# A change to a kernel

A Trainium2 kernel in raw Bass. Each change is traced through the code before it is run; then its result is given, and at the end why.

## The inputs

The reference program's inputs, by name, type and shape:

~~~text
L0_attn_x: float32 [8, 256, 128]
L0_attn_W_in: float32 [256, 128]
L0_attn_W_conv: float32 [128, 1, 4]
L0_attn_b_conv: float32 [128]
L0_attn_W_xproj: float32 [32, 128]
L0_attn_W_dt: float32 [128, 128]
L0_attn_b_dt: float32 [128]
L0_attn_A_log: float32 [128, 16]
L0_attn_ln_gamma: float32 [128]
L0_attn_ln_beta: float32 [128]
L0_attn_W_out: float32 [128, 128]
L0_attn_b_out: float32 [128]
L0_ffn_gate_w: float32 [8, 128]
L0_ffn_gate_up_w: float32 [8, 1024, 128]
L0_ffn_down_w: float32 [8, 128, 512]
~~~

## The kernel

This version passes the check below. Parts that the changes do not touch are left out, as marked.

~~~python
from contextlib import ExitStack
import concourse.bass as bass
from concourse import mybir
ALU = mybir.AluOpType
ACT = mybir.ActivationFunctionType
AX = mybir.AxisListType
F32 = mybir.dt.float32
F32R = mybir.dt.float32r
BF16 = mybir.dt.bfloat16
I32 = mybir.dt.int32
I16 = mybir.dt.int16
U32 = mybir.dt.uint32
P = 128
B, L, D = 8, 256, 128
T = B * L
C = T // P
GROUPS, GC = 4, C // 4
GT = GC * P
E, F, TOPK = 8, 512, 2
FC = F // P
J = TOPK * C
NT = (T * TOPK - E) // P + E
RING = 6
UNROLL = 6
HEAD, TAIL = 7, 2
LOOPS = (NT - TAIL - HEAD) // UNROLL
TURN_AHEAD, TURN_H_AFTER, DOWN_AFTER = 2, 1, 2
assert TURN_AHEAD <= TAIL and DOWN_AFTER <= HEAD
PUT_AFTER = RING + TURN_AHEAD + DOWN_AFTER
PER_SLOT = tuple(len(range(r, NT, RING)) for r in range(RING))
HALVES = slice(0, F // 2), slice(F // 2, F)
GATE_AND_UP = slice(0, F), slice(F, 2 * F)
GU = 2 * F
WCOLS = GU + FC * D
N = 16
TAPS = 4
PAD = TAPS
BLEN = L + PAD
EPS = 1e-5
BC_PARTS = 3
BCR = BC_PARTS * 2 * N
IN_BANK, Z_BANK, DECAY_BANK = 2, 4, 4
DT_BANK, BC_BANK = (6, 6, 6, 0), (7, 7, 7, 1)
Y_AFTER = 3
Y_BANK = (0, 1, 7, 6)
TURN_BANK = (0, 0, 0)
LGT_BANK = 7
LOGITS_BANK = (2, 2, 4, 4)
EARLY_EXPERTS = 5
PE_EXPERTS = 4
FIRST_ON_ACT = 3
START_BANK = 7
ACT_GROUPS = 2
DVE_DELTAS = 3
X_BANK, GATE_BANK, UP_BANK, HT_BANK, RESULT_BANK = 0, (1, 3), (2, 6), 7, (4, 5)
SETUP_BANK = 3, 1, 7
SPLIT_BANK = 5, 6
SPARE_BANK = 1
B_LAG, C_LAG = 5, 4
K_IOTA, K_TRI, K_CENTRE, K_IDENT = 0, P, 2 * P, 3 * P
K_TILE = 4 * P
K_BLOCK = K_TILE + NT
K_P = K_BLOCK + J
K_SEL = K_P + 1
K_COLS = K_SEL + 2 * N
V_BCONV, V_BDT, V_GAMMA, V_BETA, V_CONV = 0, 1, 2, 3, 4
V_ALOG = V_CONV + TAPS
V_COLS = V_ALOG + N
M_INX, M_INZ, M_DT, M_OUT, M_BOUT, M_BC = 0, D, 2 * D, 3 * D, 4 * D, 5 * D
M_GATE = M_BC + BCR
M_COLS = M_GATE + E
assert GU == 2 * FC * D
assert HEAD + LOOPS * UNROLL == NT - TAIL and UNROLL % RING == 0 and UNROLL % 6 == 0
def past(value):
    return not isinstance(value, int) or value > 0
def tile_steps(engine, step):
    for i in range(HEAD):
        step(i, i % UNROLL, lambda k: (i + k) // RING)
    with engine.Fori(0, LOOPS) as m:
        for u in range(UNROLL):
            step(m * UNROLL + (HEAD + u), (HEAD + u) % UNROLL,
                 lambda k: m * (UNROLL // RING) + (HEAD + u + k) // RING)
    for i in range(NT - TAIL, NT):
        step(i, i % UNROLL, lambda k: (i + k) // RING)
def within(t):
    return not isinstance(t, int) or t < NT
def macaron_block(nc, x_in, experts_in, consts_in, vectors_in, mats_in, out):
    with ExitStack() as ctx:
        def sb(name, shape, dt=F32):
            return ctx.enter_context(nc.sbuf_tensor(name, shape, dt))
        def sem(name):
            return ctx.enter_context(nc.semaphore(name))
        xn_dram = [nc.dram_tensor(f"xn_rows_{l}", (T, D), F32).ap() for l in range(2)]
        y_dram = [nc.dram_tensor(f"expert_rows_{l}", (TOPK * T, D), F32).ap() for l in range(2)]
        ps = ctx.enter_context(nc.psum_tensor("ps", [P, 8, 512], F32))
        consts = sb("consts", [P, K_COLS])
        vectors = sb("vectors", [P, V_COLS])
        mats = sb("mats", [P, M_COLS])
        ident = consts[:, K_IDENT:K_IDENT + P]
        tri_b = sb("tri_b", [P, P], BF16)
        ones_b = sb("ones_b", [P, P], BF16)
# ... lines 102 to 142 left out
        slot = sb("slot", [P, C, E])
# ... lines 144 to 146 left out
        JP = J // GROUPS
        iota_x = sb("iota_x", [P, P, JP], BF16)
        tile_x = sb("tile_x", [P, NT, JP], BF16)
        block_b = sb("block_b", [P, J], BF16)
        at_row, at_tile = 0, GROUPS * JP * P // 2
        at_ids = at_tile + J * NT // 2
        in_row = shared[:, at_row:at_tile].bitcast(BF16).rearrange("p (a r j) -> p a r j", a=GROUPS, j=JP)
        in_tile = shared[:, at_tile:at_ids].bitcast(BF16).rearrange("p (g t j) -> p g t j", g=GROUPS, t=NT)
        ids_rhs = shared[:, at_ids:at_ids + J * NT].bitcast(BF16).rearrange(
            "p (v g t j) -> p v g t j", v=2, g=GROUPS, t=NT)
        put_f = sb("put_f", [P, NT])
        put_i = sb("put_i", [P, NT], I32)
        get_i = sb("get_i", [P, NT], I32)
        le_end = sb("le_end", [P, NT, E])
        exp_f = sb("exp_f", [P, NT])
        weights_i = sb("weights_i", [P, NT], I32)
        xg = sb("xg", [P, RING, D])
        xT_hi = sb("xT_hi", [P, 3, P], F32R)
        xT_lo = sb("xT_lo", [P, 3, P], F32R)
        hidden = sb("hidden", [P, 4, F])
        gelu, hact = hidden[:, 0:2], hidden[:, 2:4]
        hT = sb("hT", [P, 3, F])
        ysb = sb("ysb", [P, RING, D])
        ids = sb("ids", [P, NT])
        gate = sb("gate", [P, T])
        ybuf = [rows.rearrange("p (k c d) -> p k c d", k=TOPK, c=GC) for rows in
                [ring_space[:, i * TOPK * GT:(i + 1) * TOPK * GT] for i in range(3)] + [gate[:, 0:TOPK * GT]]]
        delta = xn[:].rearrange("p c d -> p (c d)")
        hc = shared[:, 0:4 * GT].rearrange("p (r t) -> p r t", r=4)
        silu = shared[:, 4 * GT:6 * GT].rearrange("p (r t) -> p r t", r=2)
        soft = shared[:, 0:4 * GT]
        c_row = shared[:, 4 * GT:8 * GT].rearrange("p (r t) -> p r t", r=4)
        bc = sb("bc", [P, T], BF16)
        bc_rest = hidden[0:2 * 2 * N, 2, :]
        rings = ring_space[:, 0:6 * GT].rearrange("p (r t) -> p r t", r=6)
        lgT = shared[0:E, 4 * GT:6 * GT].rearrange("p (r t) -> p r t", r=2)
        out_scaled = shared[:, 0:4 * GT].rearrange("p (q t) -> p q t", q=GROUPS)
        bx, hs = [rings[:, 0], rings[:, 1], gelu[:, 0], gelu[:, 1]], rings[:, 2:6]
        consts_in_s, vectors_in_s, mats_in_s = sem("consts_loaded"), sem("vectors_loaded"), sem("mats_loaded")
        x_loaded = [sem(f"x_loaded_{g}") for g in range(GROUPS)]
# ... lines 187 to 203 left out
        index_ready = sem("index_ready")
        gathered = [sem(f"gathered_{r}") for r in range(RING)]
        scattered = [sem(f"scattered_{r}") for r in range(RING)]
        x_turned, xT_hi_done, xT_ready = sem("x_turned"), sem("xT_hi_done"), sem("xT_ready")
        gate_done, gelu_done = sem("gate_done"), sem("gelu_done")
        up_done, hact_done = sem("up_done"), sem("hact_done")
        h_turned, hT_ready = sem("h_turned"), sem("hT_ready")
        down_done, y_ready = sem("down_done"), sem("y_ready")
        y_loaded = [sem(f"y_loaded_{g}") for g in range(GROUPS)]
        y_scaled = [sem("y_scaled_by_act"), sem("y_scaled_by_pool")]
        x_moved = sem("x_moved")
        xz_done, silu_done, gate_ready = sem("xz_done"), sem("silu_done"), sem("gate_ready")
        proj_done, abs_done, exp_done, log_done = sem("proj_done"), sem("abs_done"), sem("exp_done"), sem("log_done")
        pos_done = sem("pos_done")
        dg_ready, bc_hi_done, bc_rest_done, bc_mid_done, bc_ready = (
            sem("dg_ready"), sem("bc_hi_done"), sem("bc_rest_done"), sem("bc_mid_done"), sem("bc_ready"))
        cb_added, decay_padded, delta_ready = sem("cb_added"), sem("decay_padded"), sem("delta_ready")
        pool_delta_ready, pool_dg_ready = sem("pool_delta_ready"), sem("pool_dg_ready")
        b_spread, c_spread, c_copied, decay_ready = sem("b_spread"), sem("c_spread"), sem("c_copied"), sem("decay_ready")
        bx_ready, h_ready, hc_ready, hc_summed = sem("bx_ready"), sem("h_ready"), sem("hc_ready"), sem("hc_summed")
        yT_ready, y_turned, out_done, out_added = sem("yT_ready"), sem("y_turned"), sem("out_done"), sem("out_added")
        out_scaled_s = sem("out_scaled")
        yvar_ready, yrstd_ready = sem("yvar_ready"), sem("yrstd_ready")
        stored = sem("stored")
        def spread(ap, axis, shape):
            return ap.unsqueeze(axis).to_broadcast(shape)
        def batch_pair(q):
            return xnT[:, 2 * q:2 * q + 2, PAD:BLEN]
        def y_bank(q):
            if isinstance(q, int):
                return ps[:, 7 - q % 2, :]
            return ps[:, bass.ds(q + 5, 1), :].rearrange("p o t -> p (o t)")
        def grp(g):
            return slice(g * GC, (g + 1) * GC)
        def wait_normalised(engine, s, g):
            if s == 0 and g >= FIRST_ON_ACT:
                engine.wait_ge(xn_last_ready, g - FIRST_ON_ACT + 1)
            elif s == 2 and g >= ACT_GROUPS:
                engine.wait_ge(xn_last_ready, GROUPS - FIRST_ON_ACT + g - ACT_GROUPS + 1)
            else:
                engine.wait_ge(xn_ready, (0, FIRST_ON_ACT, FIRST_ON_ACT + GROUPS)[s] + g + 1)
        block = ctx.enter_context(nc.Block())
        @block.sync
        def _(sp):
# ... lines 248 to 254 left out
            for l in range(2):
# ... lines 256 to 260 left out
                if l == 0:
# ... lines 262 to 264 left out
                    sp.dma_start(vectors[:], vectors_in).then_inc(vectors_in_s, 16)
                for r in range(RING):
                    sp.wait_ge(scattered[r], 16 * (l + 1) * PER_SLOT[r])
                for g in range(GROUPS):
# ... lines 269 to 275 left out
        def _(pool):
            order = [0]
            def chain(ins):
                order[0] += 1
                ins.then_inc(pool_order, 1)
                pool.wait_ge(pool_order, order[0])
# ... lines 282 to 286 left out
            def rsqrt(s, g):
                v = grp(g)
                pool.wait_ge(var_ready, s * GROUPS + g + 1)
                pool.tensor_tensor(rstd[:, v], var_e[:, v], neg_half[:, v], ALU.pow).then_inc(rstd_ready, 1)
            def rsqrt_y(g):
                v = grp(g)
                pool.wait_ge(yvar_ready, g + 1)
                pool.tensor_tensor(yrstd[:, v], var_y[:, v], neg_half[:, v], ALU.pow).then_inc(yrstd_ready, 1)
            def ffn(l):
                t0 = l * NT
                def get(t):
                    r = t % RING
                    if t >= RING:
                        pool.wait_ge(x_turned, t0 + t - RING + 1)
                    pool.indirect_dma_start(
                        out=xg[:, r, :], out_offset=None, in_=xn_dram[l],
                        in_offset=bass.IndirectOffsetOnAxis(ap=get_i[:, t:t + 1].bitcast(U32), axis=0),
                        bounds_check=T - 1, oob_is_err=False).then_inc(gathered[r], 16)
                def put(t):
                    pool.wait_ge(y_ready, t0 + t + 1)
                    pool.indirect_dma_start(
                        out=y_dram[l], in_=ysb[:, t % RING, :], in_offset=None,
                        out_offset=bass.IndirectOffsetOnAxis(ap=put_i[:, t:t + 1].bitcast(U32), axis=0),
                        bounds_check=TOPK * T - 1, oob_is_err=False).then_inc(scattered[t % RING], 16)
                pool.wait_ge(index_ready, l + 1)
                for g in range(GROUPS):
                    pool.wait_ge(xn_stored[g], 16 * (l + 1))
                for t in range(RING):
                    get(t)
                for t in range(RING, NT + PUT_AFTER):
                    if t < NT:
                        get(t)
                    if t >= PUT_AFTER:
                        put(t - PUT_AFTER)
            def scale_experts(l, g):
                pool.wait_ge(y_loaded[g], 16 * TOPK * (l + 1))
                pool.tensor_tensor(ybuf[g][:, 1], ybuf[g][:, 1],
                                   spread(half_w[:, 1, grp(g)], 2, [P, GC, D]), ALU.mult).then_inc(y_scaled[1], 1)
            def mamba():
                scale_experts(0, 0)
                scale_experts(0, 1)
                rsqrt(1, 0)
                scale_experts(0, 2)
                rsqrt(1, 1)
                scale_experts(0, 3)
                rsqrt(1, 2)
                rsqrt(1, 3)
                pool.wait_ge(setup_copied, 3)
                pool.wait_ge(xn_ready, FIRST_ON_ACT + GROUPS)
                pool.tensor_tensor(x[:], x[:], spread(out_c[:], 1, [P, C, D]), ALU.add).then_inc(cb_added, 1)
                pool.wait_ge(cb_added, 1)
                for q in range(DVE_DELTAS, GROUPS):
                    cols = slice(q * GT, (q + 1) * GT)
                    pool.wait_ge(log_done, q + 1)
                    pool.wait_ge(pos_done, q + 1)
                    pool.tensor_tensor(delta[:, cols], delta[:, cols], soft[:, cols], ALU.add
                                       ).then_inc(pool_delta_ready, 1)
                    pool.wait_ge(pool_delta_ready, q - DVE_DELTAS + 1)
                    pool.tensor_tensor(gate[:, cols], gate[:, cols], delta[:, cols], ALU.mult).then_inc(pool_dg_ready, 1)
                    pool.wait_ge(pool_dg_ready, q - DVE_DELTAS + 1)
                def step(k, n, ring_new):
                    pool.wait_ge(h_ready, k + 1)
                    pool.wait_ge(c_copied, k + 1)
                    if not ring_new:
                        pool.wait_ge(hc_summed, k - 3)
                    pool.tensor_tensor(hc[:, n % 4, :], hs[:, n % 4, :], c_row[:, n % 4, :],
                                       ALU.mult).then_inc(hc_ready, 1)
                for n in range(N):
                    step(n, n, n < 4)
                with pool.Fori(1, GROUPS) as q:
                    for n in range(N):
                        step(q * N + n, n, False)
            pool.wait_ge(consts_in_s, 16)
            pool.tensor_scalar(minus_ident[:], ident, -1.0, None, ALU.mult).then_inc(minus_ident_ready, 1)
            for g in range(GROUPS):
                rsqrt(0, g)
# ... lines 363 to 372 left out
        def _(act):
            def copy_turned(s, g):
                act.wait_ge(xn_turned, s * GROUPS + g + 1)
                nc.scalar.copy(batch_pair(g), ps[:, TURN_BANK[s] + g % 2, :].rearrange("p (b t) -> p b t", b=2)
                               ).then_inc(xnT_ready, 1)
            order = [0]
            def normalise(s, g):
                act.wait_ge(shift_ready, (FIRST_ON_ACT if s else 0) + g + 1)
                if s:
                    act.wait_ge(xn_stored[g], 16)
                for c in range(g * GC, (g + 1) * GC):
                    i = nc.scalar.activation(xn[:, c, :], x[:, c, :], ACT.Identity, bias=shift[:, c:c + 1],
                                             scale=rstd[:, c:c + 1])
                i.then_inc(xn_ready, 1)
            def copy_logits(g):
                act.wait_ge(lgT_ready, g + 1)
                if g >= 2:
                    act.wait_ge(logits_ready, GROUPS + g - 1)
                nc.scalar.copy(lgT[:, g % 2, :], ps[0:E, LGT_BANK, :]).then_inc(lgT_copied, 1)
            def scale_output(q):
                act.wait_ge(yrstd_ready, q + 1)
                act.wait_ge(out_done, q + 1)
                for c in range(GC):
                    i = nc.scalar.activation(out_scaled[:, q, c * P:(c + 1) * P], ps[:, 2 + q, c * P:(c + 1) * P],
                                             ACT.Copy, scale=yrstd[:, q * GC + c:q * GC + c + 1])
                i.then_inc(out_scaled_s, 1)
            def scale_experts(l, g):
                act.wait_ge(y_loaded[g], 16 * TOPK * (l + 1))
                for c in range(GC):
                    i = nc.scalar.activation(ybuf[g][:, 0, c, :], ybuf[g][:, 0, c, :], ACT.Copy,
                                             scale=half_w[:, 0, g * GC + c:g * GC + c + 1])
                i.then_inc(y_scaled[0], 1)
            def load_table(function, i):
                nc.scalar.activation(table_use[:, i:i + 1], consts[:, 0:1], function)
            def row_ids(l):
                act.wait_ge(in_tile_ready, l + 1)
                nc.scalar.activation(ids_rhs[:, 1], in_tile[:], ACT.Copy, scale=consts[:, K_P:K_P + 1]).then_inc(rows_ready, 1)
            def second_weight(l):
                act.wait_ge(ldiff_ready, l + 1)
                nc.scalar.activation(e2[:], ldiff[:], ACT.Exp).then_inc(e2_ready, 1)
            def ffn(l):
                t0 = l * NT
                def x_hi(t, slot):
                    act.wait_ge(x_turned, t0 + t + 1)
                    if past(t0 + t - 2):
                        act.wait_ge(up_done, t0 + t - 2)
                    nc.scalar.copy(xT_hi[:, slot % 3, :], ps[:, X_BANK, 0:P]).then_inc(xT_hi_done, 1)
                def act_gelu(t, slot):
                    act.wait_ge(gate_done, t0 + t + 1)
                    if past(t0 + t - 1):
                        act.wait_ge(hact_done, 2 * (t0 + t - 1))
                    for half in HALVES:
                        nc.scalar.activation(gelu[:, slot % 2, half], ps[:, GATE_BANK[slot % 2], half], ACT.Gelu
                                             ).then_inc(gelu_done, 1)
                def hT_copy(t, slot):
                    act.wait_ge(h_turned, t0 + t + 1)
                    if past(t0 + t - 2):
                        act.wait_ge(down_done, t0 + t - 2)
                    nc.scalar.copy(hT[:, slot % 3, :], ps[:, HT_BANK, :]).then_inc(hT_ready, 1)
                def step(i, slot, rounds):
                    act_gelu(i, slot)
                    if past(i - TURN_H_AFTER + 1):
                        hT_copy(i - TURN_H_AFTER, slot - TURN_H_AFTER)
                    if within(i + TURN_AHEAD):
                        x_hi(i + TURN_AHEAD, slot + TURN_AHEAD)
                for t in range(TURN_AHEAD):
                    x_hi(t, t)
                tile_steps(act, step)
                for t in range(NT - TURN_H_AFTER, NT):
                    hT_copy(t, t % UNROLL)
            def mamba():
                def input_silu(q):
                    act.wait_ge(xz_done, q + 1)
                    if q >= 2:
                        act.wait_ge(gate_ready, q - 1)
                    nc.scalar.activation(silu[:, q % 2, :], ps[:, IN_BANK + q % 2, :], ACT.Silu,
                                         bias=vectors[:, V_BCONV:V_BCONV + 1]).then_inc(silu_done, 1)
                def split_bc(q):
                    cols = slice(q * GT, (q + 1) * GT)
                    act.wait_ge(proj_done, q + 1)
                    if q < GROUPS - 1:
                        nc.scalar.copy(bc[0:BCR, cols], ps[0:BCR, BC_BANK[q], :]).then_inc(bc_hi_done, 1)
                    nc.scalar.activation(soft[:, cols], ps[:, DT_BANK[q], :], ACT.Abs,
                                         bias=vectors[:, V_BDT:V_BDT + 1]).then_inc(abs_done, 1)
                    if q < GROUPS - 1:
                        act.wait_ge(bc_rest_done, q + 1)
                        nc.scalar.copy(bc[0:2 * 2 * N, cols], bc_rest).then_inc(bc_mid_done, 1)
                def exp_minus(cols, groups):
                    act.wait_ge(abs_done, groups)
                    nc.scalar.activation(soft[:, cols], soft[:, cols], ACT.Exp, scale=-1.0).then_inc(exp_done, 1)
                load_table(ACT.Silu, 0)
                act.wait_ge(setup_mm, 1)
                nc.scalar.copy(conv_w[:].rearrange("p a b -> p (a b)"), ps[:, SETUP_BANK[0], :]).then_inc(setup_copied, 1)
                act.wait_ge(setup_mm, 2)
                nc.scalar.copy(out_w[:], ps[:, SETUP_BANK[1], 0:P]).then_inc(setup_copied, 1)
                for g in range(3):
                    scale_experts(0, g)
# ... lines 470 to 487 left out
                def decay(q, n):
                    from_delta = delta[:, bass.ds(q * GT, GT)].rearrange("p (b t) -> p b t", b=2)[:, :, 1:L]
                    to = ps[:, DECAY_BANK + n % 2, :].rearrange("p (b t) -> p b t", b=2)[:, :, 1:L]
                    nc.scalar.activation(to, from_delta, ACT.Exp, scale=neg_a[:, n:n + 1]).then_inc(decay_ready, 1)
                def copy_c(k, n, first, ring_new):
                    act.wait_ge(c_spread, k + 1)
                    if not ring_new:
                        act.wait_ge(hc_ready, k - 3)
                    if not first:
                        act.wait_ge(h_ready, k)
                    nc.scalar.copy(c_row[:, n % 4, :], ps[:, 2 + n % 2, :]).then_inc(c_copied, 1)
                act.wait_ge(decay_padded, 1)
                act.wait_ge(delta_ready, 1)
# ... lines 501 to 507 left out
                with act.Fori(1, GROUPS - 1) as q:
                    for n in range(N):
                        copy_c(q * N + n, n, False, False)
                        decay(q + (n + 1) // N, (n + 1) % N)
                for n in range(N):
                    copy_c((GROUPS - 1) * N + n, n, False, False)
                    if n + 1 < N:
                        decay(GROUPS - 1, n + 1)
            def hi_part(e):
                act.wait_ge(w_loaded[e], 16)
                nc.scalar.copy(w_hi[:, e, :], w_lo[:, e, :].bitcast(F32)).then_inc(w_hi_done, 1)
            def lo_part(e):
                for i, half in enumerate(GATE_AND_UP):
                    act.wait_ge(w_rest_made, 2 * e + i + 1)
                    nc.scalar.copy(w_lo[:, e, half], ps[:, SPLIT_BANK[i], :]).then_inc(w_lo_done, 1)
            for g in range(GROUPS):
                if g < FIRST_ON_ACT:
# ... lines 525 to 566 left out
        def _(pe):
            def keep_clock(n, bank=SPARE_BANK):
                for _ in range(n):
                    pe.matmul(ps[:, bank, :], ones_b[:], spread(ones_b[:], 1, [P, F // P, P]), start=True, stop=True)
            def turn_group(s, g):
                wait_normalised(pe, s, g)
                if g >= 2:
                    pe.wait_ge(xnT_ready, s * GROUPS + g - 1)
                for c in range(GC):
                    t = pe.transpose(ps[:, TURN_BANK[s] + g % 2, c * P:(c + 1) * P], xn[:, g * GC + c, :], ident)
                t.then_inc(xn_turned, 1)
            flat_hi, flat_lo, flat_down = (w[:].rearrange("p e w -> p (e w)") for w in (w_hi, w_lo, w_down))
            def split_weights(e):
                pe.wait_ge(w_hi_done, e + 1)
                if e == 0:
                    pe.wait_ge(minus_ident_ready, 1)
                for i, half in enumerate(GATE_AND_UP):
                    if e:
                        pe.wait_ge(w_lo_done, 2 * (e - 1) + i + 1)
                    pe.matmul(ps[:, SPLIT_BANK[i], :], ident, w_lo[:, e, half].bitcast(F32), start=True, stop=False)
                    pe.matmul(ps[:, SPLIT_BANK[i], :], minus_ident[:], w_hi[:, e, half],
                              start=False, stop=True).then_inc(w_rest_made, 1)
            def logits(g):
                pe.wait_ge(xnT_ready, g + 1)
                for c in range(GC):
                    at = 2 * g + c // 2, PAD + (c % 2) * P
                    m = pe.matmul(ps[:, LOGITS_BANK[g], (g * GC + c) * E:(g * GC + c + 1) * E],
                                  xnT[:, at[0], at[1]:at[1] + P], mats[:, M_GATE:M_GATE + E],
                                  start=True, stop=True)
                m.then_inc(logits_ready, 1)
            def logits_turned(g):
                pe.wait_ge(xnT_ready, 2 * GROUPS + g + 1)
                if g:
                    pe.wait_ge(lgT_copied, g)
                pe.matmul(ps[0:E, LGT_BANK, :], mats[:, M_GATE:M_GATE + E], batch_pair(g),
                          start=True, stop=True).then_inc(lgT_ready, 1)
            def logits_back(g):
                pe.wait_ge(lgT_copied, g + 1)
                for c in range(GC):
                    m = pe.transpose(ps[:, LOGITS_BANK[g], (g * GC + c) * E:(g * GC + c + 1) * E],
                                     lgT[:, g % 2, c * P:(c + 1) * P], ident[0:E, 0:E])
                m.then_inc(logits_ready, 1)
            def prefix(l):
                pe.wait_ge(picked_ready, l + 1)
                flat = picked[:].rearrange("p c e -> p (c e)")
                w = (C + 1) * E
                pe.matmul(ps[:, 3, 0:w], tri_b[:], flat, start=True, stop=False)
                for s in range(1, C + 1):
                    m = pe.matmul(ps[:, 3, s * E:w], ones_b[:], flat[:, 0:w - s * E], start=False, stop=(s == C))
                m.then_inc(prefix_ready, 1)
            def onehot(l):
                pe.wait_ge(rows_ready, l + 1)
                for g in range(GROUPS):
                    pe.wait_ge(onehot_ready, l * GROUPS + g + 1)
                    for i in range(JP):
                        j = g * JP + i
                        m = pe.matmul(ps[:, 4, 0:2 * NT], in_row[:, g, :, i],
                                      ids_rhs[:, :, g, :, i], start=(j == 0), stop=(j == J - 1))
                    m.then_inc(onehot_used, 1)
            def setup():
                pe.wait_ge(consts_ready, 1)
                for k in range(TAPS):
                    m = pe.transpose(ps[:, SETUP_BANK[0], k * P:(k + 1) * P], conv_rows[:, k, :], ident)
                m.then_inc(setup_mm, 1)
                pe.matmul(ps[:, SETUP_BANK[1], 0:P], consts[:, K_CENTRE:K_CENTRE + P], out_g[:],
                          start=True, stop=True).then_inc(setup_mm, 1)
                pe.matmul(ps[:, SETUP_BANK[2], 0:P], beta_b[:], mats[:, M_OUT:M_OUT + D],
                          start=True, stop=True).then_inc(setup_mm, 1)
            def ffn(l):
                t0 = l * NT
                def turn_x(t, slot, n):
                    r = slot % RING
                    pe.wait_ge(gathered[r], (l * PER_SLOT[r] + n + 1) * 16)
                    if past(t0 + t):
                        pe.wait_ge(xT_ready, t0 + t)
                    pe.transpose(ps[:, X_BANK, 0:P], xg[:, r, :], ident).then_inc(x_turned, 1)
                def split_product(acc, slot, expert, first):
                    hi, lo = (w[:, bass.ds(expert + first, F)] for w in (flat_hi, flat_lo))
                    pe.matmul(acc, xT_hi[:, slot % 3, :], hi, start=True, stop=False)
                    pe.matmul(acc, xT_hi[:, slot % 3, :], lo, start=False, stop=False)
                    return pe.matmul(acc, xT_lo[:, slot % 3, :], hi, start=False, stop=True)
                def gate_up(t, slot):
                    expert = weights_at(slot, GU)
                    pe.wait_ge(xT_ready, t0 + t + 1)
                    if past(t0 + t - 1):
                        pe.wait_ge(gelu_done, 2 * (t0 + t - 1))
                    split_product(ps[:, GATE_BANK[slot % 2], :], slot, expert, 0).then_inc(gate_done, 1)
                    if past(t0 + t - 1):
                        pe.wait_ge(hact_done, 2 * (t0 + t - 1))
                    split_product(ps[:, UP_BANK[slot % 2], :], slot, expert, F).then_inc(up_done, 1)
                def turn_h(t, slot):
                    if past(t0 + t):
                        pe.wait_ge(hT_ready, t0 + t)
                    for f in range(FC):
                        if f % 2 == 0:
                            pe.wait_ge(hact_done, 2 * (t0 + t) + f // 2 + 1)
                        m = pe.transpose(ps[:, HT_BANK, f * P:(f + 1) * P], hact[:, slot % 2, f * P:(f + 1) * P], ident)
                    m.then_inc(h_turned, 1)
                def down(t, slot):
                    expert = weights_at(slot, FC * D)
                    pe.wait_ge(hT_ready, t0 + t + 1)
                    if past(t0 + t - 1):
                        pe.wait_ge(y_ready, t0 + t - 1)
                    for f in range(FC):
                        m = pe.matmul(ps[:, RESULT_BANK[slot % 2], 0:D], hT[:, slot % 3, f * P:(f + 1) * P],
                                      flat_down[:, bass.ds(expert + f * D, D)], start=(f == 0), stop=(f == FC - 1))
                    m.then_inc(down_done, 1)
                def read_expert(t, slot):
                    pe.reg_load(weights_reg[slot % UNROLL], weights_i[0:1, bass.ds(t, 1)])
                def weights_at(slot, width):
                    return pe.snap(weights_reg[slot % UNROLL], min_val=0, max_val=E - 1) * width
                if l:
                    keep_clock(6)
                pe.wait_ge(index_ready, l + 1)
                if l:
                    keep_clock(10)
                read_expert(0, 0)
                for t in range(TURN_AHEAD):
                    turn_x(t, t, 0)
                pe.wait_ge(w_lo_done, 2 * PE_EXPERTS)
                pe.wait_ge(w_lo_by_dve, E - PE_EXPERTS)
                pe.wait_ge(down_loaded, 16)
                def step(i, slot, rounds):
                    if within(i + 1):
                        read_expert(i + 1, slot + 1)
                    gate_up(i, slot)
                    if past(i - TURN_H_AFTER + 1):
                        turn_h(i - TURN_H_AFTER, slot - TURN_H_AFTER)
                    if within(i + TURN_AHEAD):
                        turn_x(i + TURN_AHEAD, slot + TURN_AHEAD, rounds(TURN_AHEAD))
                    if past(i - DOWN_AFTER + 1):
                        down(i - DOWN_AFTER, slot - DOWN_AFTER)
                tile_steps(pe, step)
                for t in range(NT - TURN_H_AFTER, NT):
                    turn_h(t, t % UNROLL)
                for t in range(NT - DOWN_AFTER, NT):
                    down(t, t % UNROLL)
            def mamba():
                def through_w_in(q):
                    if q >= 2:
                        pe.wait_ge(gate_ready, q - 1)
                    pe.wait_ge(xnT_ready, GROUPS + q + 1)
                    for k in range(TAPS):
                        start = PAD - TAPS + 1 + k
                        pe.matmul(ps[:, IN_BANK + q % 2, :], conv_w[:, k, :], xnT[:, 2 * q:2 * q + 2, start:start + L],
                                  start=(k == 0), stop=(k == TAPS - 1))
                    pe.matmul(ps[:, Z_BANK + q % 2, :], mats[:, M_INZ:M_INZ + D], batch_pair(q),
                              start=True, stop=True).then_inc(xz_done, 1)
                def through_w_dt(q):
                    cols = slice(q * GT, (q + 1) * GT)
                    pe.wait_ge(gate_ready, q + 1)
                    if 0 < q < GROUPS - 1:
                        pe.wait_ge(abs_done, q)
                        pe.wait_ge(pos_done, q)
                    pe.matmul(ps[0:BCR, BC_BANK[q], :], mats[:, M_BC:M_BC + BCR], gate[:, cols], start=True, stop=True)
                    pe.matmul(ps[:, DT_BANK[q], :], mats[:, M_DT:M_DT + D], gate[:, cols],
                              start=True, stop=True).then_inc(proj_done, 1)
                setup()
                pe.wait_ge(x_moved, 1)
                pe.wait_ge(setup_copied, 3)
                keep_clock(9)
                for j in range(GROUPS + 2):
# ... lines 729 to 732 left out
                    if j >= 2:
                        through_w_dt(j - 2)
                def spread_b(q, n, first=False):
                    if not first:
                        pe.wait_ge(bx_ready, q * N + n - 1)
                    pe.matmul(ps[:, n % 2, :], sel_b[0:BCR, n:n + 1].to_broadcast([BCR, P]),
                              bc[0:BCR, bass.ds(q * GT, GT)], start=True, stop=True).then_inc(b_spread, 1)
                def spread_c(q, n, first=False):
                    if not first:
                        pe.wait_ge(c_copied, q * N + n - 1)
                    pe.matmul(ps[:, 2 + n % 2, :], sel_b[0:BCR, N + n:N + n + 1].to_broadcast([BCR, P]),
                              bc[0:BCR, bass.ds(q * GT, GT)], start=True, stop=True).then_inc(c_spread, 1)
                def spread_ahead(q, n):
                    spread_b(q + (n + B_LAG) // N, (n + B_LAG) % N)
                    spread_c(q + (n + C_LAG) // N, (n + C_LAG) % N)
                def sum_states(q, n, first):
                    k = q * N + n
                    pe.wait_ge(hc_ready, k + 1)
                    if n == 0 and not first:
                        pe.wait_ge(h_ready, (q - 1) * N + Y_AFTER + 2)
                    pe.matmul(y_bank(q), ident, hc[:, n % 4, :], start=(n == 0), stop=(n == N - 1)
                              ).then_inc(hc_summed, 1)
                pe.wait_ge(bc_ready, GROUPS)
# ... lines 756 to 759 left out
                for n in range(N):
                    sum_states(0, n, True)
                    spread_ahead(0, n)
                with pe.Fori(1, GROUPS - 1) as q:
                    for n in range(N):
                        sum_states(q, n, False)
                        spread_ahead(q, n)
                def y_rows(q):
                    pe.wait_ge(yT_ready, q + 1)
                    for c in range(GC):
                        m = pe.transpose(ps[:, Y_BANK[q], c * P:(c + 1) * P], y_chunk(q, c), ident)
                    m.then_inc(y_turned, 1)
                def through_w_out(q):
                    for c in range(GC):
                        m = pe.matmul(ps[:, 2 + q, c * P:(c + 1) * P], y_chunk(q, c), out_w[:], start=True, stop=True)
                    m.then_inc(out_done, 1)
                def y_chunk(q, c):
                    return xnT[:, 2 * q + c // 2, PAD + (c % 2) * P:PAD + (c % 2 + 1) * P]
                for n in range(N):
                    if n == N - 1:
# ... lines 780 to 784 left out
                        through_w_out(1)
                    sum_states(GROUPS - 1, n, False)
                    if n + B_LAG < N:
                        spread_b(GROUPS - 1, n + B_LAG)
# ... lines 789 to 796 left out
                for j in range(GROUPS + 2):
# ... lines 798 to 801 left out
                    if j >= 2:
                        logits_back(j - 2)
            weights_reg = [pe.alloc_register(f"weights_{r}") for r in range(UNROLL)]
            pe.wait_ge(xnT_padded, 1)
            keep_clock(24, START_BANK)
# ... lines 807 to 825 left out
        def _(dve):
            order = [0]
            def chain(ins):
                order[0] += 1
                ins.then_inc(dve_order, 1)
                dve.wait_ge(dve_order, order[0])
            def statistics(rows, g, ready_sem, var=var_e):
                for c in range(GC):
                    i = dve.bn_stats(stats[:, g * GC + c, :], rows(c))
                chain(i)
                for c in range(GC):
                    i = dve.bn_aggr(mv[:, g * GC + c, :], stats[:, g * GC + c, :])
                chain(i)
                dve.tensor_scalar(var[:, grp(g)], mv[:, grp(g), 1], EPS, None, ALU.add).then_inc(ready_sem, 1)
            def input_statistics(g):
                statistics(lambda c: x[:, g * GC + c, :], g, var_ready)
            def normalise(s, g):
                dve.wait_ge(rstd_ready, s * GROUPS + g + 1)
                if s:
                    dve.wait_ge(xn_stored[g], 16)
                for c in range(g * GC, (g + 1) * GC):
                    i = dve.tensor_scalar(xn[:, c, :], x[:, c, :], mv[:, c, 0:1], rstd[:, c:c + 1],
                                          ALU.subtract, ALU.mult)
                i.then_inc(xn_ready if s == 1 else xn_last_ready, 1)
            def mean_shift(s, g):
                dve.wait_ge(rstd_ready, s * GROUPS + g + 1)
                dve.scalar_tensor_tensor(out=shift[:, grp(g)], in0=mv[:, grp(g), 0], scalar=-1.0, in1=rstd[:, grp(g)],
                                         op0=ALU.mult, op1=ALU.mult).then_inc(shift_ready, 1)
            def route(l):
# ... lines 855 to 885 left out
                chain(dve.tensor_tensor(prod[:], top[:], spread(slot[:], 1, [P, TOPK, C, E]), ALU.mult))
                with nc.allow_low_precision(reason="one term of the sum is not 0, and it is a whole number"):
                    chain(dve.tensor_reduce(slot_i[:].rearrange("p (k c) -> p k c", k=TOPK), prod[:], AX.X, ALU.add))
                dve.tensor_scalar(slot_row[:], slot_i[:], P - 1, None, ALU.bitwise_and)
                chain(dve.tensor_scalar(slot_tile[:], slot_i[:], -P, None, ALU.bitwise_and))
                def blocks(ap, n):
                    return spread(ap.rearrange("p (g j) -> p g j", j=JP), 2, [P, GROUPS, n, JP])
                dve.tensor_tensor(in_tile[:], spread(tile_x[:], 1, [P, GROUPS, NT, JP]), blocks(slot_tile[:], NT),
                                  ALU.is_equal).then_inc(in_tile_ready, 1)
# ... lines 895 to 908 left out
            def second_weights(l):
                dve.wait_ge(e2_ready, l + 1)
                chain(dve.tensor_scalar(den[:], e2[:], 1.0, None, ALU.add))
                chain(dve.reciprocal(den[:], den[:]))
                dve.tensor_scalar(half_w[:, 0], den[:], 0.5, None, ALU.mult)
                chain(dve.tensor_tensor(half_w[:, 1], den[:], e2[:], ALU.mult))
                dve.tensor_scalar(half_w[:, 1], half_w[:, 1], 0.5, None, ALU.mult)
            def lo_part(e):
                dve.wait_ge(w_hi_done, e + 1)
                dve.tensor_tensor(w_lo[:, e, :], w_lo[:, e, :].bitcast(F32), w_hi[:, e, :].bitcast(F32),
                                  ALU.subtract).then_inc(w_lo_by_dve, 1)
            def setup():
                dve.wait_ge(mats_in_s, 16)
                dve.wait_ge(vectors_in_s, 16)
                for k in range(TAPS):
                    dve.tensor_scalar(conv_rows[:, k, :], mats[:, M_INX:M_INX + D], vectors[:, V_CONV + k:V_CONV + k + 1],
                                      None, ALU.mult)
                dve.tensor_scalar(out_g[:], mats[:, M_OUT:M_OUT + D], vectors[:, V_GAMMA:V_GAMMA + 1], None, ALU.mult)
                dve.tensor_copy(beta_b[:], vectors[:, V_BETA:V_BETA + 1].to_broadcast([P, P])).then_inc(consts_ready, 1)
                dve.wait_ge(setup_mm, 3)
                dve.tensor_tensor(out_c[:], ps[:, SETUP_BANK[2], 0:P], mats[:, M_BOUT:M_BOUT + D], ALU.add
                                  ).then_inc(setup_copied, 1)
            def ffn(l):
                t0 = l * NT
                def x_lo(t, slot):
                    dve.wait_ge(xT_hi_done, t0 + t + 1)
                    if past(t0 + t - 2):
                        dve.wait_ge(up_done, t0 + t - 2)
                    dve.tensor_tensor(xT_lo[:, slot % 3, :], ps[:, X_BANK, 0:P], xT_hi[:, slot % 3, :].bitcast(F32),
                                      ALU.subtract).then_inc(xT_ready, 1)
                def h_act(t, slot):
                    dve.wait_ge(up_done, t0 + t + 1)
                    if past(t0 + t - 1):
                        dve.wait_ge(h_turned, t0 + t - 1)
                    for i, half in enumerate(HALVES):
                        dve.wait_ge(gelu_done, 2 * (t0 + t) + i + 1)
                        dve.tensor_tensor(hact[:, slot % 2, half], ps[:, UP_BANK[slot % 2], half], gelu[:, slot % 2, half],
                                          ALU.mult).then_inc(hact_done, 1)
                def y_copy(t, slot, n):
                    r = slot % RING
                    dve.wait_ge(down_done, t0 + t + 1)
                    if past(l * PER_SLOT[r] + n):
                        dve.wait_ge(scattered[r], (l * PER_SLOT[r] + n) * 16)
                    dve.tensor_copy(ysb[:, r, :], ps[:, RESULT_BANK[slot % 2], 0:D]).then_inc(y_ready, 1)
                def step(i, slot, rounds):
                    h_act(i, slot)
                    if within(i + TURN_AHEAD):
                        x_lo(i + TURN_AHEAD, slot + TURN_AHEAD)
                    if past(i - DOWN_AFTER + 1):
                        y_copy(i - DOWN_AFTER, slot - DOWN_AFTER, rounds(-DOWN_AFTER))
                for t in range(TURN_AHEAD):
                    x_lo(t, t)
                tile_steps(dve, step)
                for t in range(NT - DOWN_AFTER, NT):
                    y_copy(t, t % UNROLL, t // RING)
            def add_experts(l, g):
                for k in range(TOPK):
                    dve.wait_ge(y_scaled[k], l * GROUPS + g + 1)
                    i = dve.tensor_tensor(x[:, grp(g), :], x[:, grp(g), :], ybuf[g][:, k], ALU.add)
                    if k == 0:
                        chain(i)
                i.then_inc(x_moved, 1)
                dve.wait_ge(x_moved, l * GROUPS + g + 1)
            def mamba():
                def gate_product(q):
                    dve.wait_ge(silu_done, q + 1)
                    dve.tensor_tensor(gate[:, q * GT:(q + 1) * GT], ps[:, Z_BANK + q % 2, :], silu[:, q % 2, :],
                                      ALU.mult).then_inc(gate_ready, 1)
# ... lines 977 to 1017 left out
                def add_delta(q):
                    cols = slice(q * GT, (q + 1) * GT)
                    dve.wait_ge(log_done, q + 1)
                    dve.tensor_tensor(delta[:, cols], delta[:, cols], soft[:, cols], ALU.add).then_inc(delta_ready, 1)
                def gate_delta(q):
                    cols = slice(q * GT, (q + 1) * GT)
                    dve.wait_ge(delta_ready, q + 1)
                    dve.tensor_tensor(gate[:, cols], gate[:, cols], delta[:, cols], ALU.mult).then_inc(dg_ready, 1)
                def y_add(q, bank=None):
                    dve.wait_ge(hc_summed, (q + 1) * N)
                    at = xnT[:, bass.ds(q * 2, 2), PAD:BLEN]
                    dve.tensor_tensor(at, (y_bank(q) if bank is None else bank).rearrange("p (b t) -> p b t", b=2), at,
                                      ALU.add).then_inc(yT_ready, 1)
                def b_times_input(q, n, ring_new=False):
                    dve.wait_ge(b_spread, q * N + n + 1)
                    if not ring_new:
                        dve.wait_ge(h_ready, q * N + n - 3)
                    dve.tensor_tensor(bx[n % 4], ps[:, n % 2, :], gate[:, bass.ds(q * GT, GT)],
                                      ALU.mult).then_inc(bx_ready, 1)
                def scan(q, n, first):
                    k = q * N + n
                    dve.wait_ge(bx_ready, k + 1)
                    dve.wait_ge(decay_ready, k + 1)
                    if not first:
                        dve.wait_ge(hc_ready, k - 3)
                    dve.tensor_tensor_scan(hs[:, n % 4, :], ps[:, DECAY_BANK + n % 2, :], bx[n % 4], 0.0,
                                           ALU.mult, ALU.add).then_inc(h_ready, 1)
                add_delta(0)
                gate_delta(0)
                dve.wait_ge(dg_ready, 1)
                b_times_input(0, 0, True)
                for n in range(N):
                    if n == N - 1:
# ... lines 1051 to 1054 left out
                    if n + 1 < DVE_DELTAS:
                        add_delta(n + 1)
                    if n % 4 == 3 and n // 4 + 1 < DVE_DELTAS:
                        gate_delta(n // 4 + 1)
                with dve.Fori(1, GROUPS - 1) as q:
# ... lines 1060 to 1070 left out
                def y_statistics(q):
                    dve.wait_ge(y_turned, q + 1)
                    statistics(lambda c: ps[:, Y_BANK[q], c * P:(c + 1) * P], q, yvar_ready, var_y)
                def add_output(q):
                    dve.wait_ge(out_scaled_s, q + 1)
                    dve.tensor_tensor(x[:, grp(q), :].rearrange("p c d -> p (c d)"),
                                      x[:, grp(q), :].rearrange("p c d -> p (c d)"), out_scaled[:, q],
                                      ALU.add).then_inc(out_added, 1)
                    dve.wait_ge(out_added, q + 1)
# ... lines 1080 to 1118 left out
_INS = ["x_rows", "experts", "consts", "vectors", "mats"]
# ... lines 1120 to 1132 left out
def kernel(**inputs):
# ... lines 1134 to 1152 left out
    args = [nc.dram_tensor(f"in_{k}", arrays[k].shape, mybir.dt.from_np(arrays[k].dtype), kind="ExternalInput").ap()
            for k in _INS]
    args.append(nc.dram_tensor("out_rows", (P, C, D), F32, kind="ExternalOutput").ap())
# ... lines 1156 to 1159 left out
~~~

## The check

Each version is built for the chip and then run in the instruction-level simulator with its race detector on. The run must end, and the outputs must be finite and agree with the reference within bounds. A version can fail by a data race, a semaphore race, a deadlock, NaN or inf, wrong values, a read of memory that it has not written, or a refusal by the build. The simulator fills memory that was never written with NaN and refuses most reads of bytes that still belong to an earlier tile.

## Change 1, to the kernel above

~~~diff
--- before.py
+++ after.py
@@ -22,10 +22,10 @@
 NT = (T * TOPK - E) // P + E
 RING = 6
 UNROLL = 6
-HEAD, TAIL = 7, 2
+HEAD, TAIL = 12, 3
 LOOPS = (NT - TAIL - HEAD) // UNROLL
-TURN_AHEAD, TURN_H_AFTER, DOWN_AFTER = 2, 1, 2
-assert TURN_AHEAD <= TAIL and DOWN_AFTER <= HEAD
+TURN_AHEAD, TURN_H_AFTER, DOWN_AFTER = 3, 2, 3
+assert TURN_AHEAD <= TAIL and DOWN_AFTER + RING <= HEAD
 PUT_AFTER = RING + TURN_AHEAD + DOWN_AFTER
 PER_SLOT = tuple(len(range(r, NT, RING)) for r in range(RING))
 HALVES = slice(0, F // 2), slice(F // 2, F)
@@ -52,7 +52,8 @@
 START_BANK = 7
 ACT_GROUPS = 2
 DVE_DELTAS = 3
-X_BANK, GATE_BANK, UP_BANK, HT_BANK, RESULT_BANK = 0, (1, 3), (2, 6), 7, (4, 5)
+X_BANK, GATE_BANK, UP_BANK, H_BANK = 0, (1, 3), (2, 6), (4, 5, 7)
+X_SLOTS = 6
 SETUP_BANK = 3, 1, 7
 SPLIT_BANK = 5, 6
 SPARE_BANK = 1
@@ -161,10 +162,10 @@
         exp_f = sb("exp_f", [P, NT])
         weights_i = sb("weights_i", [P, NT], I32)
         xg = sb("xg", [P, RING, D])
-        xT_hi = sb("xT_hi", [P, 3, P], F32R)
-        xT_lo = sb("xT_lo", [P, 3, P], F32R)
-        hidden = sb("hidden", [P, 4, F])
-        gelu, hact = hidden[:, 0:2], hidden[:, 2:4]
+        xT_hi = sb("xT_hi", [P, X_SLOTS, P], F32R)
+        xT_lo = sb("xT_lo", [P, X_SLOTS, P], F32R)
+        hidden = sb("hidden", [P, 5, F])
+        gelu, hact = hidden[:, 0:2], hidden[:, 2:5]
         hT = sb("hT", [P, 3, F])
         ysb = sb("ysb", [P, RING, D])
         ids = sb("ids", [P, NT])
@@ -225,6 +226,9 @@
         out_scaled_s = sem("out_scaled")
         yvar_ready, yrstd_ready = sem("yvar_ready"), sem("yrstd_ready")
         stored = sem("stored")
+        x_turn = ps[:, X_BANK, 0:P]
+        def result(slot):
+            return ps[:, H_BANK[slot % 3], 0:D]
         def spread(ap, axis, shape):
             return ap.unsqueeze(axis).to_broadcast(shape)
         def batch_pair(q):
@@ -414,9 +418,9 @@
                 t0 = l * NT
                 def x_hi(t, slot):
                     act.wait_ge(x_turned, t0 + t + 1)
-                    if past(t0 + t - 2):
-                        act.wait_ge(up_done, t0 + t - 2)
-                    nc.scalar.copy(xT_hi[:, slot % 3, :], ps[:, X_BANK, 0:P]).then_inc(xT_hi_done, 1)
+                    if past(t0 + t - X_SLOTS + 1):
+                        act.wait_ge(up_done, t0 + t - X_SLOTS + 1)
+                    nc.scalar.copy(xT_hi[:, slot % X_SLOTS, :], x_turn).then_inc(xT_hi_done, 1)
                 def act_gelu(t, slot):
                     act.wait_ge(gate_done, t0 + t + 1)
                     if past(t0 + t - 1):
@@ -428,7 +432,7 @@
                     act.wait_ge(h_turned, t0 + t + 1)
                     if past(t0 + t - 2):
                         act.wait_ge(down_done, t0 + t - 2)
-                    nc.scalar.copy(hT[:, slot % 3, :], ps[:, HT_BANK, :]).then_inc(hT_ready, 1)
+                    nc.scalar.copy(hT[:, slot % 3, :], ps[:, H_BANK[slot % 3], :]).then_inc(hT_ready, 1)
                 def step(i, slot, rounds):
                     act_gelu(i, slot)
                     if past(i - TURN_H_AFTER + 1):
@@ -639,12 +643,12 @@
                     pe.wait_ge(gathered[r], (l * PER_SLOT[r] + n + 1) * 16)
                     if past(t0 + t):
                         pe.wait_ge(xT_ready, t0 + t)
-                    pe.transpose(ps[:, X_BANK, 0:P], xg[:, r, :], ident).then_inc(x_turned, 1)
+                    pe.transpose(x_turn, xg[:, r, :], ident).then_inc(x_turned, 1)
                 def split_product(acc, slot, expert, first):
                     hi, lo = (w[:, bass.ds(expert + first, F)] for w in (flat_hi, flat_lo))
-                    pe.matmul(acc, xT_hi[:, slot % 3, :], hi, start=True, stop=False)
-                    pe.matmul(acc, xT_hi[:, slot % 3, :], lo, start=False, stop=False)
-                    return pe.matmul(acc, xT_lo[:, slot % 3, :], hi, start=False, stop=True)
+                    pe.matmul(acc, xT_hi[:, slot % X_SLOTS, :], hi, start=True, stop=False)
+                    pe.matmul(acc, xT_hi[:, slot % X_SLOTS, :], lo, start=False, stop=False)
+                    return pe.matmul(acc, xT_lo[:, slot % X_SLOTS, :], hi, start=False, stop=True)
                 def gate_up(t, slot):
                     expert = weights_at(slot, GU)
                     pe.wait_ge(xT_ready, t0 + t + 1)
@@ -655,20 +659,18 @@
                         pe.wait_ge(hact_done, 2 * (t0 + t - 1))
                     split_product(ps[:, UP_BANK[slot % 2], :], slot, expert, F).then_inc(up_done, 1)
                 def turn_h(t, slot):
-                    if past(t0 + t):
-                        pe.wait_ge(hT_ready, t0 + t)
+                    if past(t0 + t - 2):
+                        pe.wait_ge(y_ready, t0 + t - 2)
                     for f in range(FC):
                         if f % 2 == 0:
                             pe.wait_ge(hact_done, 2 * (t0 + t) + f // 2 + 1)
-                        m = pe.transpose(ps[:, HT_BANK, f * P:(f + 1) * P], hact[:, slot % 2, f * P:(f + 1) * P], ident)
+                        m = pe.transpose(ps[:, H_BANK[slot % 3], f * P:(f + 1) * P], hact[:, slot % 3, f * P:(f + 1) * P], ident)
                     m.then_inc(h_turned, 1)
                 def down(t, slot):
                     expert = weights_at(slot, FC * D)
                     pe.wait_ge(hT_ready, t0 + t + 1)
-                    if past(t0 + t - 1):
-                        pe.wait_ge(y_ready, t0 + t - 1)
                     for f in range(FC):
-                        m = pe.matmul(ps[:, RESULT_BANK[slot % 2], 0:D], hT[:, slot % 3, f * P:(f + 1) * P],
+                        m = pe.matmul(result(slot), hT[:, slot % 3, f * P:(f + 1) * P],
                                       flat_down[:, bass.ds(expert + f * D, D)], start=(f == 0), stop=(f == FC - 1))
                     m.then_inc(down_done, 1)
                 def read_expert(t, slot):
@@ -697,10 +699,11 @@
                     if past(i - DOWN_AFTER + 1):
                         down(i - DOWN_AFTER, slot - DOWN_AFTER)
                 tile_steps(pe, step)
-                for t in range(NT - TURN_H_AFTER, NT):
-                    turn_h(t, t % UNROLL)
-                for t in range(NT - DOWN_AFTER, NT):
-                    down(t, t % UNROLL)
+                turn_h(NT - 2, (NT - 2) % UNROLL)
+                down(NT - 3, (NT - 3) % UNROLL)
+                turn_h(NT - 1, (NT - 1) % UNROLL)
+                down(NT - 2, (NT - 2) % UNROLL)
+                down(NT - 1, (NT - 1) % UNROLL)
             def mamba():
                 def through_w_in(q):
                     if q >= 2:
@@ -932,24 +935,24 @@
                 t0 = l * NT
                 def x_lo(t, slot):
                     dve.wait_ge(xT_hi_done, t0 + t + 1)
-                    if past(t0 + t - 2):
-                        dve.wait_ge(up_done, t0 + t - 2)
-                    dve.tensor_tensor(xT_lo[:, slot % 3, :], ps[:, X_BANK, 0:P], xT_hi[:, slot % 3, :].bitcast(F32),
+                    if past(t0 + t - X_SLOTS + 1):
+                        dve.wait_ge(up_done, t0 + t - X_SLOTS + 1)
+                    dve.tensor_tensor(xT_lo[:, slot % X_SLOTS, :], x_turn, xT_hi[:, slot % X_SLOTS, :].bitcast(F32),
                                       ALU.subtract).then_inc(xT_ready, 1)
                 def h_act(t, slot):
                     dve.wait_ge(up_done, t0 + t + 1)
-                    if past(t0 + t - 1):
-                        dve.wait_ge(h_turned, t0 + t - 1)
+                    if past(t0 + t - 2):
+                        dve.wait_ge(h_turned, t0 + t - 2)
                     for i, half in enumerate(HALVES):
                         dve.wait_ge(gelu_done, 2 * (t0 + t) + i + 1)
-                        dve.tensor_tensor(hact[:, slot % 2, half], ps[:, UP_BANK[slot % 2], half], gelu[:, slot % 2, half],
+                        dve.tensor_tensor(hact[:, slot % 3, half], ps[:, UP_BANK[slot % 2], half], gelu[:, slot % 2, half],
                                           ALU.mult).then_inc(hact_done, 1)
                 def y_copy(t, slot, n):
                     r = slot % RING
                     dve.wait_ge(down_done, t0 + t + 1)
                     if past(l * PER_SLOT[r] + n):
                         dve.wait_ge(scattered[r], (l * PER_SLOT[r] + n) * 16)
-                    dve.tensor_copy(ysb[:, r, :], ps[:, RESULT_BANK[slot % 2], 0:D]).then_inc(y_ready, 1)
+                    dve.tensor_copy(ysb[:, r, :], result(slot)).then_inc(y_ready, 1)
                 def step(i, slot, rounds):
                     h_act(i, slot)
                     if within(i + TURN_AHEAD):
~~~

### Trace

1. Hunks in order.
- Constants: `HEAD, TAIL = 12, 3`, `TURN_AHEAD, TURN_H_AFTER, DOWN_AFTER = 3, 2, 3`; `LOOPS` and `PUT_AFTER` follow.
- Banks: `HT_BANK` and `RESULT_BANK` become `H_BANK = (4, 5, 7)`; `X_SLOTS = 6`.
- Buffers: `xT_hi` and `xT_lo` get 6 slots, `hidden` 5 rows, `hact` 3 slots.
- Names: `x_turn` is bank 0, columns 0:128; `result(slot)` is `H_BANK[slot % 3]`, columns 0:128.
- ACT `x_hi`: slot `% 6`, wait `up_done >= t0+t-5`.
- ACT `hT_copy`: reads `H_BANK[slot % 3]`.
- PE `turn_x`, `split_product`: new name, slot `% 6`.
- PE `turn_h`: waits `y_ready >= t0+t-2` in place of `hT_ready`. `down` loses its `y_ready` wait and writes `result(slot)`.
- PE epilogue: five calls written out.
- DVE `x_lo`, `h_act`, `y_copy`: new slots, waits and bank.

2. Counts. NT = (4096-8)//128 + 8 = 39. LOOPS = (39-3-12)//6 = 4, and 12+24 = 36 = NT-TAIL. The asserts 3 <= 3 and 3+6 <= 12 hold. PUT_AFTER = 12. PER_SLOT = (7,7,7,6,6,6). The loop covers i = 12..35, the tail 36..38. `past` is true for any register value, so the smallest loop waits must be valid. `y_copy(9)` at m=0 has rounds(-3) = (12-3)//6 = 1 and waits `scattered[3] >= 16`. `x_hi(15)` waits `up_done >= 10`. The largest look-ahead in the loop is 35+3 = 38 < 39. All are in range.

3. Rounds and negative slots. `turn_x(i+3, slot+3, rounds(3))` at m=1, u=4 has i=22, tile 25, r=(4+3)%6=1, n=1+19//6=4=25//6. It waits `gathered[1] >= 80` for l=0, the fifth gather of slot 1 (tiles 1,7,13,19,25). In the prologue `turn_x(t, t, 0)` has n=0 for t=0..2. `down(i-3, slot-3)` with slot 0 gives -3, so -3%3 = 0 and -3%6 = 3, matching tile 9 or 15.

4. Weight registers: is `weights_reg[t % 6]` reloaded before `down(t)` snaps it? `down(t)` sits at step t+3. The reload is `read_expert(t+6)` at step t+5. No load follows step 37, so the epilogue `down(36..38)` finds registers 0, 1, 2 holding tiles 36, 37, 38.

5. The shared bank `H_BANK[t % 3]` sees, per tile, `turn_h(t)`, `hT_copy(t)`, `down(t)` and `y_copy(t)`. `hT_copy` waits `h_turned >= t+1`. `down` waits `hT_ready >= t+1`, so the ACT read has ended before the bank is overwritten. `y_copy` waits `down_done >= t+1`. The next user, `turn_h(t+3)`, waits `y_ready >= t+1`, which is `y_copy(t)`. At t=4 (bank 5), `turn_h(7)` waits `y_ready >= 5`. The Trainium skill, PSUM — Partial Sum Buffer, asks that two engines be kept off one bank and quadrant, reads included; each handover has a wait on an increment attached to the instruction itself. The `down` group opens with `start=(f == 0)`. Its four matmuls are consecutive, so no other start clears the bank's bits mid-group.

6. The layer boundary. t0 = 39 for l=1 and 39%3 = 0. `turn_h(0)` waits `y_ready >= 37`, tile 36 of layer 0, whose bank is `H_BANK[0]`. For `gelu` parity and the six X slots, 39 is not a multiple, but `turn_x(0)` waits `index_ready >= 2`, a route that follows the `ffn(0)` results. Those lines are left out.

7. `xT_hi` and `xT_lo`. `x_hi(t)` overwrites the slot of tile t-6 after `up_done >= t-5`, the last matmul of `gate_up(t-6)`; matmuls complete in program order. The DVE read of that slot in `x_lo(t-6)` precedes `gate_up(t-6)` through `xT_ready >= t-5`. Bank 0: `turn_x(t)` waits `xT_ready >= t`, and `x_lo(t-1)` itself waited on `xT_hi_done`.

8. `hact` and `gelu`. `h_act(t)` writes slot t%3 after `h_turned >= t-2`, the end of `turn_h(t-3)`, its last reader. `turn_h(t)` waits `hact_done >= 2t+1` and `2t+3`: f=0 needs 2t+0+1, and f=2 has f//2 = 1, so the second value is 2t+2, not 2t+3. Both match the two halves. `gelu` keeps two slots, guarded by `hact_done >= 2(t-1)`. `hT_copy(t)` waits `down_done >= t-2`, the reader of slot t%3 at tile t-3.

9. Is there a cycle among PE, ACT and DVE? Order per step i:
- PE: G(i), TH(i-2), TX(i+3), D(i-3).
- ACT: gelu(i), hTc(i-2), xhi(i+3).
- DVE: hact(i), xlo(i+3), yc(i-3).

G(i) needs xlo(i) from step i-3 and gelu, hact of i-2. TH(i-2) needs yc(i-5) from step i-2. TX(i+3) needs xlo(i+2) from step i-1. D(i-3) needs hTc(i-3) from step i-1. hact(i) needs G(i), gelu(i) and TH(i-3). hTc(i-2) needs TH(i-2) and D(i-5). Every wait points to an earlier step or forward along one step. In the prologue TX(1) needs xlo(0) and TX(2) needs xlo(1), both in the DVE prologue.

10. Pool order. Iteration t issues `get(t)`, needing TX(t-6) at PE step t-9, then `put(t-12)`, needing yc(t-12) at DVE step t-9. TX(i+3) needs `get(i+3)`, behind `put(i-10)`, which needs yc(i-10) from step i-7. yc(j) waits for the scatter of tile j-6. `put(j-6)` is at iteration j+6, behind `get(j+6)`, which needs TX(j) from step j-3, while yc(j) is at step j+3. For j=6: `get(12)` needs `x_turned >= 7`, then `put(0)`. The last iteration is 50, `put(38)`.

11. Epilogue. The tail ends with TH(36) and D(35). PE then runs TH(37), D(36), TH(38), D(37), D(38). TH(37) needs `y_ready >= 35`, yc(34) at step 37. TH(38) needs yc(35) at DVE step 38, which needs D(35), already issued. ACT runs hTc(37), needing `down_done >= 35`, and hTc(38), needing D(35). DVE runs yc(36..38) with n=6: `scattered[0] >= 96` is `put(30)`, at iteration 42. Each of `h_turned`, `hT_ready`, `down_done` and `y_ready` totals 39 per layer.

12. Other users of the banks. `split_weights` uses banks 5 and 6 with ACT `lo_part`; PE waits `w_lo_done >= 8` before the steps. `onehot` writes bank 4, and PE waits `index_ready` before any `turn_h`. The logits banks 2, 4 and 7 are used ahead of routing. After `ffn`, `setup` writes banks 3, 1 and 7 at once. Is bank 7 still being read? `H_BANK[38 % 3]` = 7. `down(38)` writes it last, and `y_copy(38)` on DVE reads it afterwards. In `mamba`, PE calls `setup()` first: `pe.wait_ge(consts_ready, 1)`, then `pe.matmul(ps[:, SETUP_BANK[2], 0:P], beta_b[:], ...)` into bank 7, columns 0:128, the bytes of `result(38)`. The old code held only `hT` in bank 7, closed by `hT_ready` in `down(38)`, with results in banks 4 and 5.

13. Does `consts_ready` order it? It is raised in DVE `setup()`, whose call site is left out. That function also holds `dve.wait_ge(setup_mm, 3)`, raised by PE's `setup` only after `down(38)`. Placed before the end of DVE `ffn(0)`, it would block the `y_copy`, `x_lo` and `h_act` calls that PE needs, and the passing version would hang. So DVE `setup` follows `y_copy(38)` in the queue. Still, queue position is issue order. The increment rides on the later `tensor_copy(beta_b ...)`, after the `mats_in_s` and `vectors_in_s` waits and five more DVE operations. The Trainium skill, VectorE: DVE Perf Modes, states that an operation does not start until the earlier one's pipe has emptied; its warning concerns write visibility, whereas this hazard is a finished read. The PSUM read is over before `consts_ready` rises. `keep_clock` uses bank 1 by default, as in `keep_clock(9)` after `setup`.

14. Space. Growth per partition is 2 × 3 × 512 + 2048 = 5120 bytes; the total cannot be formed from the printed lines. `bc_rest = hidden[0:64, 2, :]` and `bx` keep their rows. No operand changes engine or dtype.

15. Weighing. The rings, counts and epilogue close by named waits, and no cycle appears. The riskiest new access is the `setup` matmul into bank 7 after `y_copy(38)`, closed by `pe.wait_ge(consts_ready, 1)` through DVE's pipe order alone, with no wait on `y_ready`. The unknown SBUF total is the second risk. Neither follows to a failure from the printed lines, so the forecast is a pass, with a data race on bank 7 as the likeliest alternative.

Verdict before the run: it passes the check (chance of passing: 57 in 100).

### Result

The version passed the check. It also gave the right result on a Trainium2 chip.

## Why change 1 passed

A near version failed with a data race:

~~~text
PsumBankConflict: PSUM bank conflict (core 0): Activation READ(ps) and the earlier PE WRITE(ps) both use PSUM bank 0, partitions 0-31, and nothing orders them: the earlier instruction is PE instruction #123 and engine Activation is only synchronized with PE instructions through #122.
Prior Instruction I-2170 :  PE Matmult wait:S[gathered_1]>=16 out=[dt.float32@ps_set+128:[[4096, 128], [1, 128]]] in=[dt.float32@consts_set+384:[[616, 128], [1, 128]], dt.float32@xg_set+128:[[768, 128], [1, 128]]] start_tensor_calc=True stop_tensor_calc=True is_transpose=True tile_size=(128, 128) tile_position=(0, 0)  update:S[x_turned]++1
[cut]
~~~

From that version to this one (the hunks that bear on the fault; 6 others are left out):

~~~diff
--- before.py
+++ after.py
@@ -227,8 +227,7 @@
         yvar_ready, yrstd_ready = sem("yvar_ready"), sem("yrstd_ready")
         stored = sem("stored")
-        def x_turn(slot):
-            return ps[:, X_BANK, slot % 2 * P:(slot % 2 + 1) * P]
+        x_turn = ps[:, X_BANK, 0:P]
         def result(slot):
-            return ps[:, RESULT_BANK, slot % 2 * D:(slot % 2 + 1) * D]
+            return ps[:, H_BANK[slot % 3], 0:D]
         def spread(ap, axis, shape):
             return ap.unsqueeze(axis).to_broadcast(shape)
@@ -422,5 +421,5 @@
                     if past(t0 + t - X_SLOTS + 1):
                         act.wait_ge(up_done, t0 + t - X_SLOTS + 1)
-                    nc.scalar.copy(xT_hi[:, slot % X_SLOTS, :], x_turn(slot)).then_inc(xT_hi_done, 1)
+                    nc.scalar.copy(xT_hi[:, slot % X_SLOTS, :], x_turn).then_inc(xT_hi_done, 1)
                 def act_gelu(t, slot):
                     act.wait_ge(gate_done, t0 + t + 1)
@@ -643,7 +642,7 @@
                     r = slot % RING
                     pe.wait_ge(gathered[r], (l * PER_SLOT[r] + n + 1) * 16)
-                    if past(t0 + t - 1):
-                        pe.wait_ge(xT_ready, t0 + t - 1)
-                    pe.transpose(x_turn(slot), xg[:, r, :], ident).then_inc(x_turned, 1)
+                    if past(t0 + t):
+                        pe.wait_ge(xT_ready, t0 + t)
+                    pe.transpose(x_turn, xg[:, r, :], ident).then_inc(x_turned, 1)
                 def split_product(acc, slot, expert, first):
                     hi, lo = (w[:, bass.ds(expert + first, F)] for w in (flat_hi, flat_lo))
~~~

The tightest spot is PSUM bank 0, which `turn_x` writes and both `x_hi` (ACT) and `x_lo` (DVE) read, with three transposes now issued back to back in the prologue. `pe.wait_ge(xT_ready, t0 + t)` keeps it right. For t=1, PE waits for `x_lo(0)`, which itself waited `xT_hi_done >= 1`, so both reads of tile 0 have ended. The original kernel had the same wait.

The near version split bank 0 into two column halves by `slot % 2` and waited only `xT_ready >= t0 + t - 1`. For t=1 in layer 0, `past(0)` is false, so no such wait is emitted. The message's I-2170 is that transpose: it waits `gathered_1>=16` and writes `ps_set+128`. The ACT read is `x_hi(0)` on columns 0:128, since `x_hi(1)` waits `x_turned >= 2`, which this transpose raises; ACT is synchronized only through PE #122, and the transpose is #123.

The rule comes from the message and from the Trainium skill, PSUM — Partial Sum Buffer: two engines must be kept apart by bank and quadrant, and different columns of one bank still collide. That page reports an error status and mostly wrong data for colliding readers; no chip run of the near version is shown.

The new shared banks `H_BANK` hold likewise: `turn_h` waits `y_ready >= t0 + t - 2`, `down` waits `hT_ready >= t0 + t + 1`.

The trace in hindsight. Step 7 closed the place where the near version broke: `turn_x(t)` waits `xT_ready >= t`, behind `xT_hi_done`. Steps 5 and 9 to 11 closed the shared banks and the cycle. Step 8 wrote "`2t+3`"; the value is 2t+2, as the same step then says. Step 13 cited the VectorE page for "does not start until the earlier one's pipe has emptied"; that page adds that an operation which is not held starts earlier. Steps 6, 12 and 13 rested on left-out lines (routing, call order of `setup`). The result settles that the 5120 extra bytes fit and that the detector reports no conflict on bank 7; the wait before that matmul, `pe.wait_ge(consts_ready, 1)`, is printed, while the call order of DVE `setup` stays unprinted.

To carry over. When a pipeline is deepened or PSUM buffers are regrouped, check for each bank that the next PE write waits for every ACT and DVE reader of that bank, starting with the prologue tiles where a guarded wait may be skipped. Two column ranges of one bank on the same partitions are not a double buffer.
